# A change to a kernel

A Trainium2 kernel in raw Bass. Each change is traced through the code before it is run; then its result is given, and at the end why.

## The inputs

The reference program's inputs, by name, type and shape:

~~~text
x: float32 [2, 1024, 256]
ctx_512: float32 [2, 64, 128]
g_xattn: float32 [2]
g_ffn: float32 [2]
L0_xattn_ln1_g: float32 [256]
L0_xattn_ln1_b: float32 [256]
L0_xattn_ln2_g: float32 [256]
L0_xattn_ln2_b: float32 [256]
L0_xattn_a1_wq: float32 [16, 256, 32]
L0_xattn_a1_wk: float32 [16, 256, 32]
L0_xattn_a1_wv: float32 [16, 256, 32]
L0_xattn_a1_li1_w: float32 [512, 256]
L0_xattn_a1_li1_b: float32 [256]
L0_xattn_a1_lnx_g: float32 [256]
L0_xattn_a1_lnx_b: float32 [256]
L0_xattn_a1_lny_g: float32 [256]
L0_xattn_a1_lny_b: float32 [256]
L0_xattn_a1_ln3_g: float32 [256]
L0_xattn_a1_ln3_b: float32 [256]
L0_xattn_a1_li2_w: float32 [256, 1024]
L0_xattn_a1_li2_b: float32 [1024]
L0_xattn_a1_li3_w: float32 [1024, 256]
L0_xattn_a1_li3_b: float32 [256]
L0_xattn_a2_wq: float32 [16, 256, 32]
L0_xattn_a2_wk: float32 [16, 128, 32]
L0_xattn_a2_wv: float32 [16, 128, 32]
L0_xattn_a2_li1_w: float32 [512, 256]
L0_xattn_a2_li1_b: float32 [256]
L0_xattn_a2_lnx_g: float32 [256]
L0_xattn_a2_lnx_b: float32 [256]
L0_xattn_a2_lny_g: float32 [128]
L0_xattn_a2_lny_b: float32 [128]
L0_xattn_a2_ln3_g: float32 [256]
L0_xattn_a2_ln3_b: float32 [256]
L0_xattn_a2_li2_w: float32 [256, 1024]
L0_xattn_a2_li2_b: float32 [1024]
L0_xattn_a2_li3_w: float32 [1024, 256]
L0_xattn_a2_li3_b: float32 [256]
L0_ffn_wqkv: float32 [2, 256, 1536]
L0_ffn_q_scale: float32 [2, 64]
L0_ffn_k_scale: float32 [2, 64]
L0_ffn_wo: float32 [2, 512, 256]
L0_ffn_ln_g: float32 [2, 256]
L0_ffn_ln_b: float32 [2, 256]
L0_ffn_w1: float32 [2, 256, 1364]
L0_ffn_b1: float32 [2, 1364]
L0_ffn_w2: float32 [2, 682, 256]
L0_ffn_b2: float32 [2, 256]
L1_xattn_Wq: float32 [256, 256]
L1_xattn_bq: float32 [256]
L1_xattn_Wk: float32 [128, 256]
L1_xattn_bk: float32 [256]
L1_xattn_Wv: float32 [128, 256]
L1_xattn_bv: float32 [256]
L1_xattn_Wo: float32 [256, 256]
L1_xattn_bo: float32 [256]
L1_ffn_norm_weight: float32 [256]
L1_ffn_router_weight: float32 [16, 256]
L1_ffn_router_bias: float32 [16]
L1_ffn_fc1_weight: float32 [16, 1024, 256]
L1_ffn_fc1_bias: float32 [16, 1024]
L1_ffn_fc2_weight: float32 [16, 256, 1024]
L1_ffn_fc2_bias: float32 [16, 256]
~~~

## The kernel

This version passes the check below. Parts that the changes do not touch are left out, as marked.

~~~python
def build(nc, io, out):
    import concourse.bass as bass
    from concourse import mybir
    from collections import namedtuple
    from contextlib import ExitStack
    F32, F16, BF16, U32, I32 = mybir.dt.float32, mybir.dt.float16, mybir.dt.bfloat16, mybir.dt.uint32, mybir.dt.int32
    ALU = mybir.AluOpType
    ACT = mybir.ActivationFunctionType
    X = mybir.AxisListType.X
    P = 128
    B, N, D = io["x"].shape
    TOK = B * N
    NT = TOK // P
    TPB = N // P
    J = 4
    G = NT // J
    GW = J * P
    KD = D // P
    EPS = 1e-5
    def signals(phase, names):
        sems = []
        for n in names.split():
            sems.append(nc.alloc_semaphore(f"{phase}_{n.lstrip('@')}"))
            if not n.startswith("@"):
                nc.gpsimd.sem_inc(sems[-1], 1)
        nc.all_engine_barrier()
        return namedtuple("Signals", names.replace("@", ""))(*sems)
    def release(s):
        nc.clear_and_free_semaphores(list(s))
    stack = ExitStack()
    def sb(name, shape, dt=F32, where=None):
        return (where or stack).enter_context(nc.sbuf_tensor(name, shape, dt))
    def ps(name, shape, where, dt=F32):
        return where.enter_context(nc.psum_tensor(name, shape, dt))
    def chan(ap):
        return ap.rearrange("(k p) -> p k", p=P)
    def rows(ap):
        return ap.unsqueeze(0).to_broadcast([P, ap.shape[0]])
    with stack:
        xres = sb("xres", [P, NT, D])
        x0res = sb("x0res", [P, NT, D])
        ident = sb("ident", [P, P])
        eps = sb("eps", [P, 1])
        power = sb("power", [P, 2 * J])
        gate = sb("gate", [P, 4])
        stats = sb("stats", [P, J, 6])
        moments = sb("moments", [P, J, 2])
# ... lines 48 to 50 left out
        LN = "ln_stats ln_moments ln_std ln_rstd ln_out"
        def wait_apart(e, signal, value):
            e.wait_ge(signal, value)
            e.sem_inc(waited, 1)
        def ln_vector(e, s, n, src, dst, out=None):
# ... lines 56 to 67 left out
        def ln_scalar(a, s, n):
            a.wait_ge(s.ln_moments, 1 + n * J + J)
            a.activation(std[:, :], moments[:, :, 1], ACT.Sqrt, bias=eps[:, 0:1]).then_inc(s.ln_std, 1)
# ... lines 71 to 73 left out
            def _(sp):
                for q in range(4):
                    sp.dma_start(xres[:, q * J:(q + 1) * J, :],
                                 io["x"].rearrange("b (t p) c -> p (b t) c", p=P)[:, q * J:(q + 1) * J, :]).then_inc(s.x_in, 16)
                sp.dma_start(gate[:, 0:2], rows(io["g_xattn"])).then_inc(s.gates_in, 16)
                sp.dma_start(gate[:, 2:4], rows(io["g_ffn"])).then_inc(s.gates_in, 16)
                sp.wait_ge(s.x_in, 1 + 64)
            @block.gpsimd
            def _(pool):
                pool.memset(ident[:], 0.0).then_inc(s.zeroed, 1)
                wait_apart(pool, s.zeroed, 1 + 1)
                pool.affine_select(out=ident[:], in_=ident[:], compare_op=ALU.not_equal, fill=1.0,
                                   base=0, pattern=[[-1, P]], channel_multiplier=1).then_inc(s.ident_done, 1)
                pool.memset(eps[:], EPS).then_inc(s.eps_done, 1)
                pool.memset(power[:], -0.5).then_inc(s.eps_done, 1)
            @block.scalar
            def _(act):
                act.wait_ge(s.gates_in, 1 + 32)
                act.activation(gate[:], gate[:], ACT.Tanh).then_inc(s.tanh_done, 1)
        release(s)
        H1, _, D1 = io["L0_xattn_a1_wq"].shape
        HD = H1 * D1
        MC = HD // P
# ... lines 97 to 131 left out
        attn = ExitStack()
        ores = sb("ores", [P, B * MC, N], F32, attn)
# ... lines 134 to 189 left out
            xT = sb("xT", [P, KD, GW], F32, c)
# ... lines 191 to 254 left out
                def _(pool):
                    wait_apart(pool, s.aff_in, 1 + 96)
                    with pool.Fori(0, B, 1) as b:
                        for gg in range(G // B):
                            g = b * (G // B) + gg
                            for j in range(J):
                                wait_apart(pool, s.ln_out, 1 + g * 12 + 5 + j)
                                pool.tensor_tensor(z[:, j, :], z[:, j, :], ln1g[:], ALU.mult).then_inc(s.scaled, 1)
                                wait_apart(pool, s.scaled, 1 + g * J + j + 1)
                                pool.tensor_tensor(x0res[:, g * J + j, :], z[:, j, :], ln1b[:], ALU.add).then_inc(s.x0_done, 1)
# ... lines 265 to 321 left out
        with ExitStack() as c:
            QUAD = 4
# ... lines 324 to 327 left out
            after = sb("after", [P, P], F32, c)
# ... lines 329 to 353 left out
                def _(sp):
                    load_quad(sp, 1)
                    next_count = t1_ahead(sp, s.next_in) + x2_ahead(sp, s.next_in)
                    for quad in range(2, QUADS):
                        sp.wait_ge(s.scores, QUAD * TPB * (quad - 1))
                        load_quad(sp, quad)
                    sp.wait_ge(s.next_in, next_count)
# ... lines 361 to 453 left out
                    def exponent(n):
                        tile = n // QUAD
                        act.wait_ge(s.max_done, n + 1)
                        if n >= 3:
                            act.wait_ge(s.turned, n - 2)
                        if n % QUAD == 0 and tile >= 2:
                            act.wait_ge(s.rinv_done, tile - 1)
                        act.activation(prob[:, n % 3, :], slots[n % 4][:], ACT.Exp, bias=negmax[:, n % 4:n % 4 + 1],
                                       accum_out=rowsum[:, tile % 2, n % QUAD:n % QUAD + 1]).then_inc(s.exp_done, 1)
# ... lines 463 to 521 left out
                var = sb(phase + "var", [P, 2, J], F32, c)
# ... lines 523 to 532 left out
                        def base(g):
                            if g > 0:
                                pool.wait_ge(s.x1_done, g * 2)
                            for j in range(J):
                                pool.tensor_tensor(xb[:, j, :], x0res[:, g * J + j, :], b1[:], ALU.add).then_inc(s.base_done, 1)
# ... lines 538 to 698 left out
        def cross_attention(phase, H, DK, src, res, weights, affine, biases, scale, ahead):
            W = H * DK
            MC = W // P
# ... lines 702 to 708 left out
            with ExitStack() as c:
# ... lines 710 to 729 left out
                xT = sb(phase + "xT", [P, 2, KD, GW], F32, c)
# ... lines 731 to 751 left out
                with nc.Block() as block:
                    @block.sync
                    def _(sp):
                        sp.wait_ge(s.next_in, ahead(sp, s.next_in))
# ... lines 756 to 796 left out
                    def _(dve):
# ... lines 798 to 845 left out
                        def outputs(t):
# ... lines 847 to 849 left out
                            at = t % TPB * P
# ... lines 851 to 871 left out
                    def _(act):
                        def y_out():
                            act.wait_ge(s.y_turned, 1)
                            if affine:
                                act.activation(yT[:], sps[0][:, 0:P], ACT.Identity, bias=yaff[:, 1:2],
                                               scale=yaff[:, 0:1]).then_inc(s.yT_done, 1)
                            else:
                                act.copy(yT[:], sps[0][:, 0:P]).then_inc(s.yT_done, 1)
                        def keys():
                            act.wait_ge(s.kv_made, 1)
                            for m in range(MC):
                                if biases:
                                    act.activation(kT[:, m, :], sps[1][:, m * P:(m + 1) * P], ACT.Identity,
                                                   bias=bk[:, m:m + 1]).then_inc(s.kT_done, 1)
# ... lines 886 to 894 left out
                        def exponent(t):
                            act.wait_ge(s.prob_ready, t + 1)
                            act.activation(prob[:, t % 2, :], prob[:, t % 2, :], ACT.Exp, scale=scale).then_inc(s.exp_done, 1)
                        def inputs(t):
# ... lines 899 to 902 left out
                            if affine:
                                for k in range(KD):
                                    ins = act.activation(xT[:, g % 2, k, j * P:(j + 1) * P], zps[:, k * P:(k + 1) * P], ACT.Identity,
                                                         bias=aff[:, 1, k:k + 1], scale=aff[:, 0, k:k + 1])
# ... lines 907 to 932 left out
                    def _(pe):
# ... lines 934 to 958 left out
                        def project(n):
                            g, m = n // J, n % J
                            pe.wait_ge(s.xT_done, J * g + J)
                            if chunk(n) > 0:
                                pe.wait_ge(s.qT_done, chunk(n))
                            for k in range(KD):
                                mm = pe.matmul(qps[:], wq[:, k, m * P:(m + 1) * P], xT[:, g % 2, k, :],
                                               start=(k == 0), stop=(k == KD - 1))
                            mm.then_inc(s.q_done, 1)
# ... lines 968 to 1017 left out
        DEPTH, _, INNER3 = io["L0_ffn_wqkv"].shape
        HL, DL = INNER3 // 3 // io["L0_ffn_q_scale"].shape[1], io["L0_ffn_q_scale"].shape[1]
        INNER = HL * DL
# ... lines 1021 to 1023 left out
        def local_attention(l, ahead):
            U = 4
            LEAD_QK, LEAD_X = 3, 4
            HB = N + 1
            SHIFT = B * HB + 1
            ph = f"la{l}"
            with ExitStack() as c:
                wqkv = sb(ph + "w", [P, KD, 3, INNER], F32, c)
                wo = sb(ph + "wo", [P, INNER // P, D], F32, c)
# ... lines 1033 to 1053 left out
                rwide = sb(ph + "rw", [P, HL, DL], F32, c)
# ... lines 1055 to 1072 left out
                with nc.Block() as block:
                    @block.sync
                    def _(sp):
                        sp.dma_start(wqkv[:], io["L0_ffn_wqkv"][l].rearrange("(k p) (t n) -> p k t n", p=P, t=3)).then_inc(s.w_in, 16)
                        for n, name in enumerate(["L0_ffn_q_scale", "L0_ffn_k_scale"]):
                            sp.dma_start(scl[:, n, :], rows(io[name][l])).then_inc(s.tab_in, 16)
                        for tab, name in ((cosr, "rotary_cos"), (sinr, "rotary_sin")):
                            sp.dma_start(tab[:], io[name].rearrange("(t p) q d -> p t q d", p=P)).then_inc(s.tab_in, 16)
                        sp.dma_start(wo[:], io["L0_ffn_wo"][l].rearrange("(m p) n -> p m n", p=P)).then_inc(s.wo_in, 16)
                        sp.wait_ge(s.next_in, ahead(sp, s.next_in))
                    @block.gpsimd
                    def _(pool):
# ... lines 1085 to 1091 left out
                        pool.affine_select(out=maskf[:, 1, 0, :], in_=maskf[:, 1, 0, :], compare_op=ALU.is_ge, fill=NEG,
                                           base=0, pattern=[[1, P]], channel_multiplier=-1).then_inc(s.built2, 1)
                        for w in range(2):
                            pool.affine_select(out=maskf[:, w, 1, :], in_=maskf[:, w, 1, :], compare_op=ALU.is_ge, fill=NEG,
                                               base=0, pattern=[[-1, P]], channel_multiplier=1).then_inc(s.built2, 1)
# ... lines 1097 to 1123 left out
                    def _(dve):
# ... lines 1125 to 1165 left out
                        def row_max(t):
                            for half in range(2):
                                dve.wait_ge(s.scores, 2 * t + half + 1)
                                dve.tensor_reduce(nmax[:, half * HL // 2:(half + 1) * HL // 2],
                                                  bs[:, half * 1024:(half + 1) * 1024].rearrange("p (s t) -> p s t", t=2 * P), X, ALU.max,
                                                  negate=True).then_inc(s.max_done, 1)
# ... lines 1172 to 1212 left out
                    def _(act):
# ... lines 1214 to 1233 left out
                        def exponents(t):
# ... lines 1235 to 1237 left out
                            for half in range(2):
                                act.wait_ge(s.max_done, 2 * t + half + 1)
                                for h in heads(half):
                                    ins = act.activation(prob[:, h, :], bs[:, slot(h) * 256:(slot(h) + 1) * 256], ACT.Exp,
                                                         bias=nmax[:, slot(h):slot(h) + 1], accum_out=rsum[:, h:h + 1])
# ... lines 1243 to 1246 left out
                        def shifted(t):
                            b, at = t // TPB, t % TPB * P
# ... lines 1249 to 1267 left out
                    def _(pe):
                        pe.wait_ge(s.w_in, 16)
                        pe.wait_ge(s.built1, 5)
                        def shifted_rows(t, k):
                            at = t // TPB * HB + t % TPB * P
# ... lines 1273 to 1405 left out
        def gated_ffn(l, weights):
# ... lines 1407 to 1410 left out
            with ExitStack() as c:
# ... lines 1412 to 1418 left out
                tps = [ps(f"{ph}t{i}", [P, GW], c) for i in range(2)]
# ... lines 1420 to 1429 left out
                with nc.Block() as block:
                    @block.sync
                    def _(sp):
                        for lo, hi in ((0, 112), (112, 127)):
                            sp.dma_start(late[lo + 1:hi + 1, :, :], x0res[lo:hi, :, HALF:D]).then_inc(s.late_in, 16)
                        sp.wait_ge(s.row_zero, 1 + 1)
                        for b in range(B):
                            sp.dma_start(late[0:1, b * TPB + 1:(b + 1) * TPB, :],
                                         x0res[P - 1:P, b * TPB:(b + 1) * TPB - 1, HALF:D]).then_inc(s.late_in, 16)
                    @block.gpsimd
                    def _(pool):
                        pool.memset(late[0:1, :, :], 0.0).then_inc(s.row_zero, 1)
                        with pool.Fori(0, G, 1) as g:
                            wait_apart(pool, s.x_done, 1 + g * 2)
                            for j in range(J):
                                pool.tensor_tensor(xb[:, j, :], x0res[:, g * J + j, :], b2[:], ALU.add).then_inc(s.base_done, 1)
                    @block.vector
                    def _(dve):
                        def norm(g):
# ... lines 1449 to 1458 left out
                            for j in range(J):
                                for a, src in ((0, x0res[:, g * J + j, 0:HALF]), (1, late[:, g * J + j, :])):
                                    ins = dve.tensor_scalar(z[:, j, a * HALF:(a + 1) * HALF], src, moments[:, j, 0:1],
                                                            rstd[:, j:j + 1], ALU.subtract, ALU.mult)
                                ins.then_inc(s.ln_out, 1)
                        def step(g, more):
                            dve.wait_ge(s.p3_done, 1 + g * J)
                            for f, (f0, n) in enumerate(FCH):
                                dve.wait_ge(s.gelu_done, 1 + g * NF + f + 1)
                                dve.scalar_tensor_tensor(out=hT[0:n, f, :], in0=pa[f % 2][0:n, :], scalar=b1[0:n, 0, f:f + 1],
                                                         in1=gl[0:n, f % 2, :], op0=ALU.add, op1=ALU.mult).then_inc(s.h_done, 1)
                            if more:
                                norm(g + 1)
                            dve.wait_ge(s.base_done, 1 + g * J + J)
                            for q in range(2):
                                dve.wait_ge(s.p3_done, 1 + g * J + 2 * q + 2)
                                dve.tensor_tensor(x0res[:, bass.ds(g * J + 2 * q, 2), :], p3[q][:], xb[:, 2 * q:2 * q + 2, :],
                                                  ALU.add).then_inc(s.x_done, 1)
                            if l == DEPTH - 1:
                                dve.wait_ge(s.x_done, 1 + g * 2 + 2)
                                for j in range(J):
                                    dve.scalar_tensor_tensor(out=xres[:, g * J + j, :], in0=x0res[:, g * J + j, :],
                                                             scalar=gate[:, 2:3], in1=xres[:, g * J + j, :],
                                                             op0=ALU.mult, op1=ALU.add).then_inc(s.gated, 1)
# ... lines 1483 to 1485 left out
                    def _(act):
                        def step(g, more):
                            act.wait_ge(s.ag_done, 1 + g * NF)
                            for k in range(KD):
                                act.wait_ge(s.zT_turned, 1 + g * KD + k + 1)
                                act.activation(zT[:, k, :], tps[k][:], ACT.Identity, bias=aff[:, 1, k:k + 1],
                                               scale=aff[:, 0, k:k + 1]).then_inc(s.zT_done, 1)
                            for f, (f0, n) in enumerate(FCH):
                                act.wait_ge(s.ag_done, 1 + g * NF + f + 1)
                                act.wait_ge(s.h_done, 1 + g * NF + max(f - 1, 0))
                                act.activation(gl[0:n, f % 2, :], pg[f % 2][0:n, :], ACT.Gelu, bias=b1[0:n, 1, f:f + 1]).then_inc(s.gelu_done, 1)
                            if more:
                                ln_scalar(act, s, g + 1)
                        steps(act, lambda g: ln_scalar(act, s, g), step)
                    @block.tensor
                    def _(pe):
                        def turn(g):
                            pe.wait_ge(s.ln_out, 1 + g * J + J)
                            pe.wait_ge(s.zT_done, 1 + g * KD)
                            for k in range(KD):
                                for j in range(J):
                                    mm = pe.transpose(tps[k][:, j * P:(j + 1) * P], z[:, j, k * P:(k + 1) * P], ident[:])
                                mm.then_inc(s.zT_turned, 1)
                        def step(g, more):
                            pe.wait_ge(s.zT_done, 1 + g * KD + KD)
                            for f, (f0, n) in enumerate(FCH):
                                pe.wait_ge(s.h_done, 1 + g * NF + max(f - 1, 0))
# ... lines 1513 to 1517 left out
                            pe.wait_ge(s.h_done, 1 + g * NF + NF)
                            pe.wait_ge(s.x_done, 1 + g * 2)
# ... lines 1520 to 1524 left out
                                                   start=(f == 0), stop=(f == NF - 1))
                                mm.then_inc(s.p3_done, 1)
                        steps(pe, turn, step)
                release(s)
        H3 = 16
        D3 = D // H3
        MC3 = D // P
        x3_ctx = ExitStack()
        biases3 = (io["L1_xattn_bq"], io["L1_xattn_bk"], io["L1_xattn_bv"])
        x3_weights, x3_ahead = cross_weights("x3", D, None, None, io["L1_xattn_Wq"], io["L1_xattn_Wk"], io["L1_xattn_Wv"],
                                             biases3, x3_ctx)
        for l in range(DEPTH):
            with ExitStack() as weights_stack:
                ffn, ffn_ahead = ffn_weights(l, weights_stack)
                def next_ahead(sp, sem):
                    return ffn_ahead(sp, sem) + (x3_ahead(sp, sem) if l == DEPTH - 1 else 0)
                local_attention(l, next_ahead)
                gated_ffn(l, ffn)
        attn = ExitStack()
        ores = sb("ores3", [P, B * MC3, N], F32, attn)
        E = io["L1_ffn_router_bias"].shape[0]
        wo = sb("r_wo", [P, KD, D], F32, attn)
# ... lines 1547 to 1559 stand in the diff
        CAP = max(1, -(-TOK // E))
        ROW = D + E
        AROW = D + 1
        assert CAP == P
        token_rows = nc.dram_tensor("token_rows", (TOK, ROW), F32).ap()
        mixed = nc.dram_tensor("mixed", (TOK, AROW), F32).ap()
        moe = ExitStack()
        logitsT = sb("logitsT", [E, TOK], F32, moe)
        idxT = sb("idxT", [P, E], U32, moe)
        RING = 4
        w1e = sb("w1e", [P, RING, KD, FE], F32, moe)
        w2e = sb("w2e", [P, RING, FE // P, D], F32, moe)
# ... lines 1572 to 1702 stand in the diff
                                 io["L1_ffn_fc2_bias"].rearrange("e c -> (e c)").unsqueeze(0).to_broadcast([P, E * D])).then_inc(s.next_in, 16)
# ... lines 1704 to 1727 stand in the diff
            xe = sb("xe", [P, E, ROW], F32, c)
            xeT = sb("xeT", [P, 2, D], F32, c)
            hT = sb("hTe", [P, 2, FC, P], F32, c)
            gated = sb("gated", [P, 2, AROW], F32, c)
            bx = [ps(f"bx{i}", [P, D], c) for i in range(2)]
            bh = [ps(f"bh{i}", [P, FC, P], c) for i in range(2)]
            by = [ps(f"by{i}", [P, D], c) for i in range(2)]
            s = signals("e", "@w_in0 @w_in1 @w_in2 @w_in3 @turned @xT_done @fc1_done @gelu_done "
                        "@fc2_done @gate_done @biased @weighted @added")
            w_in = (s.w_in0, s.w_in1, s.w_in2, s.w_in3)
            x_in = [nc.alloc_semaphore(f"e_x_in{i}") for i in range(E)]
            with nc.Block() as block:
                @block.sync
                def _(sp):
                    for e in range(RING, E):
                        r = e % RING
                        sp.wait_ge(s.fc2_done, e - RING + 1)
                        sp.dma_start(w1e[:, r, :, :], io["fc1_T"][e].rearrange("(k p) f -> p k f", p=P)).then_inc(w_in[r], 16)
                        sp.dma_start(w2e[:, r, :, :], io["fc2_T"][e].rearrange("(k p) c -> p k c", p=P)).then_inc(w_in[r], 16)
                @block.gpsimd
                def _(pool):
                    for e in range(E):
                        pool.indirect_dma_start(out=xe[:, e, :], out_offset=None, in_=token_rows,
                                                in_offset=bass.IndirectOffsetOnAxis(ap=idxT[:, e:e + 1], axis=0)).then_inc(x_in[e], 16)
                    for e in range(E):
# ... lines 1753 to 1755 left out
                        pool.indirect_dma_start(out=mixed, out_offset=bass.IndirectOffsetOnAxis(ap=idxT[:, e:e + 1], axis=0),
                                                in_=gated[:, e % 2, :], in_offset=None, compute_op=ALU.add).then_inc(s.added, 16)
                    pool.wait_ge(s.added, 16 * E)
                @block.vector
                def _(dve):
                    def tokens(e):
                        dve.wait_ge(s.turned, e + 1)
                        if e >= 2:
                            dve.wait_ge(s.fc1_done, e - 1)
                        dve.tensor_copy(xeT[:, e % 2, :], bx[e % 2][:]).then_inc(s.xT_done, 1)
                    def weigh(e):
# ... lines 1767 to 1771 left out
                        dve.tensor_tensor(gated[:, e % 2, 0:D], by[e % 2][:], b2e[:, e, :], ALU.add).then_inc(s.biased, 1)
                        dve.wait_ge(s.biased, e + 1)
                        dve.tensor_scalar(gated[:, e % 2, 0:D], gated[:, e % 2, 0:D], xe[:, e, D + e:D + e + 1], None,
                                          ALU.mult).then_inc(s.weighted, 1)
                    tokens(0)
                    tokens(1)
                    for e in range(E):
                        if e + 2 < E:
# ... lines 1780 to 1782 left out
                def _(act):
                    for e in range(E):
                        act.wait_ge(s.fc1_done, e + 1)
                        if e >= 2:
                            act.wait_ge(s.fc2_done, e - 1)
                        for f in range(FC):
                            ins = act.activation(hT[:, e % 2, f, :], bh[e % 2][:, f, :], ACT.Gelu, bias=b1e[:, e, f:f + 1])
                        ins.then_inc(s.gelu_done, 1)
                @block.tensor
                def _(pe):
                    def turn(e):
                        pe.wait_ge(x_in[e], 16)
                        if e >= 2:
                            pe.wait_ge(s.xT_done, e - 1)
                        for k in range(KD):
                            mm = pe.transpose(bx[e % 2][:, k * P:(k + 1) * P], xe[:, e, k * P:(k + 1) * P], ident[:])
                        mm.then_inc(s.turned, 1)
                    def fc1(e):
                        if e >= RING:
                            pe.wait_ge(w_in[e % RING], 32 * (e // RING))
                        pe.wait_ge(s.xT_done, e + 1)
                        if e >= 2:
                            pe.wait_ge(s.gelu_done, e - 1)
                        for f in range(FC):
                            for k in range(KD):
                                mm = pe.matmul(bh[e % 2][:, f, :], w1e[:, e % RING, k, f * P:(f + 1) * P],
# ... lines 1809 to 1829 left out
        with ExitStack() as c:
            acc = sb("acc", [P, NT, AROW], F32, c)
            none = sb("none", [P, NT], F32, c)
            coef = sb("coef", [P, NT], F32, c)
# ... lines 1834 to 1838 left out
                def _(sp):
                    for g in range(G):
                        sp.dma_start(acc[:, g * J:(g + 1) * J, :],
                                     mixed.rearrange("(t p) c -> p t c", p=P)[:, g * J:(g + 1) * J, :]).then_inc(got[g], 16)
                    for g in range(G):
                        sp.wait_ge(s.x_done, 1 + g * J + J)
                        sp.dma_start(out.rearrange("b (t p) c -> p (b t) c", p=P)[:, g * J:(g + 1) * J, :],
                                     fin[:, g * J:(g + 1) * J, :]).then_inc(s.x_out, 16)
                    sp.wait_ge(s.x_out, 1 + 16 * G)
# ... lines 1848 to 1869 left out
def shape_constants(tokens=1024, dim=64, window=128):
# ... lines 1871 to 1875 left out
    base = ((half + np.float32(0.4 * dim)) / np.float32(1.4 * dim)).astype(np.float32)
    power = (t - tokens // 2) / np.float32(window // 2)
    scale = (base[None, :] ** power[:, None]).astype(np.float32)
# ... lines 1879 to 1884 left out
def kernel(**inputs):
# ... lines 1886 to 1890 left out
    for block in ("a1", "a2"):
# ... lines 1892 to 1899 left out
    arrays, io = {}, {}
    for name, a in given.items():
        arrays["in_" + name] = a
        io[name] = nc.dram_tensor("in_" + name, a.shape, mybir.dt.from_np(a.dtype), kind="ExternalInput").ap()
# ... lines 1904 to 1906 left out
~~~

## The check

Each version is built for the chip and then run in the instruction-level simulator with its race detector on. The run must end, and the outputs must be finite and agree with the reference within bounds. A version can fail by a data race, a semaphore race, a deadlock, NaN or inf, wrong values, a read of memory that it has not written, or a refusal by the build. The simulator fills memory that was never written with NaN and refuses most reads of bytes that still belong to an earlier tile.

## Change 1, to the kernel above

~~~diff
--- before.py
+++ after.py
@@ -1547,13 +1547,13 @@
         bo = sb("r_bo", [P, D], F32, attn)
         nw = sb("r_nw", [P, D], F32, attn)
         rw = sb("r_rw", [P, KD, E], F32, attn)
-        rb = sb("r_rb", [P, E], F32, attn)
+        rb = sb("r_rb", [E, 1], F32, attn)
         def router_ahead(sp, sem):
             count = dealt_rows(sp, sem, wo, io["L1_xattn_Wo"], 2 * D3)
             sp.dma_start(bo[:], rows(io["L1_xattn_bo"])).then_inc(sem, 16)
             sp.dma_start(nw[:], rows(io["L1_ffn_norm_weight"])).then_inc(sem, 16)
             sp.dma_start(rw[:], io["router_wT"].rearrange("(k p) n -> p k n", p=P)).then_inc(sem, 16)
-            sp.dma_start(rb[:], rows(io["L1_ffn_router_bias"])).then_inc(sem, 16)
+            sp.dma_start(rb[:], io["L1_ffn_router_bias"].unsqueeze(1)).then_inc(sem, 16)
             return count + 64
         cross_attention("x3", H3, D3, lambda t: xres[:, t, :], ores, x3_weights, False, biases3, D3 ** -0.5, router_ahead)
         FE = io["L1_ffn_fc1_bias"].shape[1]
@@ -1572,131 +1572,43 @@
         b1e = sb("b1e", [P, E, FE // P], F32, moe)
         b2e = sb("b2e", [P, E, D], F32, moe)
         with ExitStack() as c:
-            y = sb("r_y", [P, J, D], F32, c)
-            h = sb("r_h", [P, J, D], F32, c)
-            junk = sb("r_junk", [P, D], F32, c)
-            ms = sb("r_ms", [P, J], F32, c)
-            rms = sb("r_rms", [P, J], F32, c)
+            gbo = sb("r_gbo", [P, D], F32, c)
+            stat = sb("r_stat", [P, J, 6], F32, c)
+            mom = sb("r_mom", [P, 2, J, 2], F32, c)
+            var = sb("r_var", [P, J], F32, c)
+            share = sb("r_share", [P, J], F32, c)
+            rstd1 = sb("r_rstd", [P, J], F32, c)
             rrms = sb("r_rr", [P, J], F32, c)
-            row = sb("r_row", [P, J, ROW], F32, c)
+            coef = sb("r_coef", [P, 2, J], F32, c)
+            h = sb("r_h", [P, 2, J, D], F32, c)
+            row = sb("r_row", [P, 2, J, ROW], F32, c)
             xT = sb("r_xT", [P, KD, GW], F32, c)
-            lg = sb("r_lg", [P, J, E], F32, c)
             top = sb("r_top", [P, J], F32, c)
             ex = sb("r_ex", [P, J, E], F32, c)
             den = sb("r_den", [P, J], F32, c)
             rden = sb("r_rden", [P, J], F32, c)
             zero = sb("r_zero", [P, AROW], F32, c)
+            best = sb("best", [E, 8], F32, c)
+            where8 = sb("where8", [E, 8], U32, c)
+            chosen = sb("chosen", [E, CAP], F32, c)
             tps = [ps(f"r_t{i}", [P, GW], c) for i in range(2)]
-            p1 = [ps(f"r_p{i}", [P, 2, D], c) for i in range(2)]
+            p1 = [ps(f"r_p{i}", [P, 2, D], c) for i in range(4)]
             plg = ps("r_lgps", [P, J, E], c)
             plt = ps("r_ltps", [E, GW], c)
-            s = signals("r", LN + " zeroed mixed_zero p1_done y_done x_done squared "
-                        "rms_done rrms_done xn_done xn_turned xT_done lg_done lg_ready top_done shifted exp_done den_done "
-                        "rden_done probs_done lgT_done lgT_out rows_out")
+            s = signals("r", "@zeroed @mixed_zero @gbo_done @base_done @p1_done @x_done @stats @moments @var_done @rstd_done @ratio1 @ratio2 "
+                        "@ratio_eps @rrms_done @coef_done @h_done @row_done @row_turned @xT_done @lgT_done @lgT_out @lg_turned "
+                        "@top_done @shifted @exp_done @den_done @rden_done @probs_done @rows_out "
+                        "@next_in @best_done @found @kept @removed @turned @idx_done")
             with nc.Block() as block:
                 @block.sync
                 def _(sp):
-                    sp.wait_ge(s.zeroed, 1 + 1)
+                    sp.wait_ge(s.zeroed, 1)
                     sp.dma_start(mixed.rearrange("(t p) c -> p t c", p=P),
                                  zero[:].unsqueeze(1).to_broadcast([P, NT, AROW])).then_inc(s.mixed_zero, 16)
-                    with sp.Fori(0, G, 1) as g:
-                        sp.wait_ge(s.probs_done, 1 + g + 1)
-                        sp.dma_start(token_rows.rearrange("(t p) c -> p t c", p=P)[:, bass.ts(g, J), :], row[:]).then_inc(s.rows_out, 16)
-                    sp.wait_ge(s.rows_out, 1 + 16 * G)
-                    sp.wait_ge(s.mixed_zero, 1 + 16)
-                @block.gpsimd
-                def _(pool):
-                    pool.memset(zero[:], 0.0).then_inc(s.zeroed, 1)
-                @block.vector
-                def _(dve):
-                    with dve.Fori(0, G, 1) as g:
-                        for q in range(2):
-                            dve.wait_ge(s.p1_done, 1 + g * J + 2 * q + 2)
-                            dve.tensor_tensor(y[:, 2 * q:2 * q + 2, :], p1[q][:], bo[:].unsqueeze(1).to_broadcast([P, 2, D]),
-                                              ALU.add).then_inc(s.y_done, 1)
-                        dve.wait_ge(s.y_done, 1 + g * 2 + 2)
-                        for j in range(J):
-                            dve.scalar_tensor_tensor(out=xres[:, g * J + j, :], in0=y[:, j, :], scalar=gate[:, 1:2],
-                                                     in1=xres[:, g * J + j, :], op0=ALU.mult, op1=ALU.add).then_inc(s.x_done, 1)
-                        wait_apart(dve, s.x_done, 1 + g * J + J)
-                        ln_vector(dve, s, g, lambda j: xres[:, g * J + j, :], lambda j: h[:, j, :])
-                        dve.wait_ge(s.rms_done, 1 + g + 1)
-                        dve.reciprocal(rrms[:], rms[:]).then_inc(s.rrms_done, 1)
-                        dve.wait_ge(s.rrms_done, 1 + g + 1)
-                        dve.wait_ge(s.rows_out, 1 + g * 16)
-                        for j in range(J):
-                            dve.scalar_tensor_tensor(out=row[:, j, 0:D], in0=h[:, j, :], scalar=rrms[:, j:j + 1],
-                                                     in1=nw[:], op0=ALU.mult, op1=ALU.mult).then_inc(s.xn_done, 1)
-                        dve.wait_ge(s.lg_done, 1 + g + 1)
-                        dve.wait_ge(s.lgT_done, 1 + g)
-                        dve.tensor_tensor(lg[:], plg[:], rb[:].unsqueeze(1).to_broadcast([P, J, E]), ALU.add).then_inc(s.lg_ready, 1)
-                        dve.wait_ge(s.lg_ready, 1 + g + 1)
-                        dve.tensor_reduce(top[:], lg[:], X, ALU.max, negate=True).then_inc(s.top_done, 1)
-                        dve.wait_ge(s.top_done, 1 + g + 1)
-                        dve.tensor_tensor(ex[:], lg[:], top[:].unsqueeze(2).to_broadcast([P, J, E]), ALU.add).then_inc(s.shifted, 1)
-                        dve.wait_ge(s.exp_done, 1 + g + 1)
-                        dve.tensor_reduce(den[:], ex[:], X, ALU.add).then_inc(s.den_done, 1)
-                        dve.wait_ge(s.den_done, 1 + g + 1)
-                        dve.reciprocal(rden[:], den[:]).then_inc(s.rden_done, 1)
-                        dve.wait_ge(s.rden_done, 1 + g + 1)
-                        dve.tensor_tensor(row[:, :, D:ROW], ex[:], rden[:].unsqueeze(2).to_broadcast([P, J, E]), ALU.mult).then_inc(s.probs_done, 1)
-                @block.scalar
-                def _(act):
-                    with act.Fori(0, G, 1) as g:
-                        ln_scalar(act, s, g)
-                        for j in range(J):
-                            act.wait_ge(s.ln_out, 1 + g * J + j + 1)
-                            if j > 0:
-                                act.wait_ge(s.squared, 1 + g * J + j)
-                            act.activation(junk[:], h[:, j, :], ACT.Square, accum_out=ms[:, j:j + 1]).then_inc(s.squared, 1)
-                        act.wait_ge(s.squared, 1 + g * J + J)
-                        act.activation(rms[:], ms[:], ACT.Sqrt, bias=eps[:, 0:1], scale=1.0 / D).then_inc(s.rms_done, 1)
-                        act.wait_ge(s.lg_done, 1 + g)
-                        for k in range(KD):
-                            act.wait_ge(s.xn_turned, 1 + g * KD + k + 1)
-                            act.copy(xT[:, k, :], tps[k][:]).then_inc(s.xT_done, 1)
-                        act.wait_ge(s.shifted, 1 + g + 1)
-                        act.activation(ex[:], ex[:], ACT.Exp).then_inc(s.exp_done, 1)
-                        act.wait_ge(s.lgT_done, 1 + g + 1)
-                        act.copy(logitsT[:, bass.ts(g, GW)], plt[:]).then_inc(s.lgT_out, 1)
-                @block.tensor
-                def _(pe):
                     for g in range(G):
-                        pe.wait_ge(s.y_done, 1 + g * 2)
-                        for j in range(J):
-                            for k in range(KD):
-                                t = g * J + j
-                                mm = pe.matmul(p1[j // 2][:, j % 2, :], ores[:, t // TPB * MC3 + k, t % TPB * P:(t % TPB + 1) * P], wo[:, k, :],
-                                               start=(k == 0), stop=(k == KD - 1))
-                            mm.then_inc(s.p1_done, 1)
-                        pe.wait_ge(s.xn_done, 1 + g * J + J)
-                        pe.wait_ge(s.xT_done, 1 + g * KD)
-                        for k in range(KD):
-                            for j in range(J):
-                                mm = pe.transpose(tps[k][:, j * P:(j + 1) * P], row[:, j, k * P:(k + 1) * P], ident[:])
-                            mm.then_inc(s.xn_turned, 1)
-                        pe.wait_ge(s.xT_done, 1 + g * KD + KD)
-                        pe.wait_ge(s.lg_ready, 1 + g)
-                        for j in range(J):
-                            for k in range(KD):
-                                mm = pe.matmul(plg[:, j, :], xT[:, k, j * P:(j + 1) * P], rw[:, k, :],
-                                               start=(k == 0), stop=(k == KD - 1))
-                        mm.then_inc(s.lg_done, 1)
-                        pe.wait_ge(s.lg_ready, 1 + g + 1)
-                        pe.wait_ge(s.lgT_out, 1 + g)
-                        for j in range(J):
-                            mm = pe.transpose(plt[:, j * P:(j + 1) * P], lg[:, j, :], ident[:])
-                        mm.then_inc(s.lgT_done, 1)
-            release(s)
-        with ExitStack() as c:
-            best = sb("best", [E, 8], F32, c)
-            where8 = sb("where8", [E, 8], U32, c)
-            chosen = sb("chosen", [E, CAP], F32, c)
-            pidx = ps("pidx", [P, E], c)
-            s = signals("top", "next_in best_done found kept removed turned idx_done")
-            with nc.Block() as block:
-                @block.sync
-                def _(sp):
+                        sp.wait_ge(s.probs_done, g + 1)
+                        sp.dma_start(token_rows.rearrange("(t p) c -> p t c", p=P)[:, g * J:(g + 1) * J, :],
+                                     row[:, g % 2, :, :]).then_inc(s.rows_out, 16)
                     with nc.allow_non_contiguous_dma(reason="biases by channel"):
                         sp.dma_start(b1e[:], io["L1_ffn_fc1_bias"].rearrange("e (k p) -> p e k", p=P)).then_inc(s.next_in, 16)
                     sp.dma_start(b2e[:].rearrange("p e c -> p (e c)"),
@@ -1704,24 +1616,178 @@
                     for r in range(RING):
                         sp.dma_start(w1e[:, r, :, :], io["fc1_T"][r].rearrange("(k p) f -> p k f", p=P)).then_inc(s.next_in, 16)
                         sp.dma_start(w2e[:, r, :, :], io["fc2_T"][r].rearrange("(k p) c -> p k c", p=P)).then_inc(s.next_in, 16)
-                    sp.wait_ge(s.next_in, 1 + 32 + 32 * RING)
+                    sp.wait_ge(s.rows_out, 16 * G)
+                    sp.wait_ge(s.mixed_zero, 16)
+                    sp.wait_ge(s.next_in, 32 + 32 * RING)
+                @block.gpsimd
+                def _(pool):
+                    def base(g):
+                        for j in range(J):
+                            pool.tensor_tensor(xres[:, g * J + j, :], xres[:, g * J + j, :], gbo[:], ALU.add).then_inc(s.base_done, 1)
+                    def coefficients(g):
+                        pool.wait_ge(s.moments, g * J + J)
+                        pool.tensor_scalar(var[:], mom[:, g % 2, :, 1], EPS, None, ALU.add).then_inc(s.var_done, 1)
+                        pool.wait_ge(s.var_done, g + 1)
+                        pool.tensor_tensor(rstd1[:], var[:], power[:, 0:J], ALU.pow).then_inc(s.rstd_done, 1)
+                        pool.wait_ge(s.rstd_done, g + 1)
+                        pool.tensor_tensor(share[:], mom[:, g % 2, :, 1], rstd1[:], ALU.mult).then_inc(s.ratio1, 1)
+                        pool.wait_ge(s.ratio1, g + 1)
+                        pool.tensor_tensor(share[:], share[:], rstd1[:], ALU.mult).then_inc(s.ratio2, 1)
+                        pool.wait_ge(s.ratio2, g + 1)
+                        pool.tensor_scalar(share[:], share[:], EPS, None, ALU.add).then_inc(s.ratio_eps, 1)
+                        pool.wait_ge(s.ratio_eps, g + 1)
+                        pool.tensor_tensor(rrms[:], share[:], power[:, 0:J], ALU.pow).then_inc(s.rrms_done, 1)
+                        pool.wait_ge(s.rrms_done, g + 1)
+                        if g >= 2:
+                            pool.wait_ge(s.row_done, (g - 1) * J)
+                        pool.tensor_tensor(coef[:, g % 2, :], rstd1[:], rrms[:], ALU.mult).then_inc(s.coef_done, 1)
+                    pool.wait_ge(s.gbo_done, 1)
+                    base(0)
+                    pool.memset(zero[:], 0.0).then_inc(s.zeroed, 1)
+                    base(1)
+                    for g in range(G):
+                        coefficients(g)
+                        if g + 2 < G:
+                            base(g + 2)
                 @block.vector
                 def _(dve):
-                    with dve.Fori(0, CAP // 8, 1) as r:
-                        wait_apart(dve, s.removed, 1 + r)
+                    def advance(g):
+                        for j in range(J):
+                            t = g * J + j
+                            dve.wait_ge(s.p1_done, t + 1)
+                            dve.wait_ge(s.base_done, t + 1)
+                            dve.scalar_tensor_tensor(out=xres[:, t, :], in0=p1[g % 2 * 2 + j // 2][:, j % 2, :], scalar=gate[:, 1:2],
+                                                     in1=xres[:, t, :], op0=ALU.mult, op1=ALU.add).then_inc(s.x_done, 1)
+                        for j in range(J):
+                            dve.wait_ge(s.x_done, g * J + j + 1)
+                            dve.bn_stats(stat[:, j, :], xres[:, g * J + j, :]).then_inc(s.stats, 1)
+                        if g >= 2:
+                            dve.wait_ge(s.coef_done, g - 1)
+                        for j in range(J):
+                            dve.wait_ge(s.stats, g * J + j + 1)
+                            dve.bn_aggr(mom[:, g % 2, j, :], stat[:, j, :]).then_inc(s.moments, 1)
+                        if g >= 2:
+                            dve.wait_ge(s.row_done, (g - 1) * J)
+                        for j in range(J):
+                            dve.wait_ge(s.moments, g * J + j + 1)
+                            dve.scalar_tensor_tensor(out=h[:, g % 2, j, :], in0=xres[:, g * J + j, :], scalar=mom[:, g % 2, j, 0:1],
+                                                     in1=nw[:], op0=ALU.subtract, op1=ALU.mult).then_inc(s.h_done, 1)
+                    def shift(g):
+                        dve.wait_ge(s.lg_turned, g + 1)
+                        dve.tensor_reduce(top[:], plg[:], X, ALU.max, negate=True).then_inc(s.top_done, 1)
+                        dve.wait_ge(s.top_done, g + 1)
+                        if g > 0:
+                            dve.wait_ge(s.probs_done, g)
+                        dve.tensor_tensor(ex[:], plg[:], top[:].unsqueeze(2).to_broadcast([P, J, E]), ALU.add).then_inc(s.shifted, 1)
+                    def share_out(g):
+                        dve.wait_ge(s.exp_done, g + 1)
+                        dve.tensor_reduce(den[:], ex[:], X, ALU.add).then_inc(s.den_done, 1)
+                        dve.wait_ge(s.den_done, g + 1)
+                        dve.reciprocal(rden[:], den[:]).then_inc(s.rden_done, 1)
+                        dve.wait_ge(s.rden_done, g + 1)
+                        if g >= 2:
+                            dve.wait_ge(s.rows_out, (g - 1) * 16)
+                        dve.wait_ge(s.row_done, g * J + J)
+                        dve.tensor_tensor(row[:, g % 2, :, D:ROW], ex[:], rden[:].unsqueeze(2).to_broadcast([P, J, E]),
+                                          ALU.mult).then_inc(s.probs_done, 1)
+                    dve.tensor_scalar(gbo[:], bo[:], gate[:, 1:2], None, ALU.mult).then_inc(s.gbo_done, 1)
+                    advance(0)
+                    advance(1)
+                    for g in range(G):
+                        shift(g)
+                        if g + 2 < G:
+                            advance(g + 2)
+                        share_out(g)
+                    dve.wait_ge(s.lgT_out, G)
+                    for r in range(CAP // 8):
+                        if r > 0:
+                            dve.wait_ge(s.removed, r)
                         dve.max(best[:], logitsT[:]).then_inc(s.best_done, 1)
-                        wait_apart(dve, s.best_done, 1 + r + 1)
-                        wait_apart(dve, s.kept, 1 + r)
+                        dve.wait_ge(s.best_done, r + 1)
+                        if r > 0:
+                            dve.wait_ge(s.kept, r)
                         dve.max_index(where8[:], best[:], logitsT[:]).then_inc(s.found, 1)
-                        wait_apart(dve, s.found, 1 + r + 1)
-                        dve.match_replace(logitsT[:], best[:], logitsT[:], -3.4028235e38).then_inc(s.removed, 1)
-                        dve.tensor_copy(chosen[:, bass.ts(r, 8)], where8[:]).then_inc(s.kept, 1)
-                    dve.wait_ge(s.turned, 1 + 1)
-                    dve.tensor_copy(idxT[:], pidx[:]).then_inc(s.idx_done, 1)
+                        dve.wait_ge(s.found, r + 1)
+                        if r + 1 < CAP // 8:
+                            dve.match_replace(logitsT[:], best[:], logitsT[:], -3.4028235e38).then_inc(s.removed, 1)
+                        dve.tensor_copy(chosen[:, r * 8:(r + 1) * 8], where8[:]).then_inc(s.kept, 1)
+                    dve.wait_ge(s.turned, 1)
+                    dve.tensor_copy(idxT[:], plg[:, 0, :]).then_inc(s.idx_done, 1)
+                @block.scalar
+                def _(act):
+                    def rows_ready(g):
+                        act.wait_ge(s.coef_done, g + 1)
+                        if g >= 2:
+                            act.wait_ge(s.rows_out, (g - 1) * 16)
+                        for j in range(J):
+                            act.wait_ge(s.h_done, g * J + j + 1)
+                            act.activation(row[:, g % 2, j, 0:D], h[:, g % 2, j, :], ACT.Copy,
+                                           scale=coef[:, g % 2, j:j + 1]).then_inc(s.row_done, 1)
+                    def turned_rows(g):
+                        if g > 0:
+                            act.wait_ge(s.lgT_done, g)
+                        for k in range(KD):
+                            act.wait_ge(s.row_turned, g * KD + k + 1)
+                            act.copy(xT[:, k, :], tps[k][:]).then_inc(s.xT_done, 1)
+                    def biased(g):
+                        act.wait_ge(s.lgT_done, g + 1)
+                        act.activation(logitsT[:, g * GW:(g + 1) * GW], plt[:], ACT.Identity, bias=rb[:, 0:1]).then_inc(s.lgT_out, 1)
+                    def exponent(g):
+                        act.wait_ge(s.shifted, g + 1)
+                        act.activation(ex[:], ex[:], ACT.Exp).then_inc(s.exp_done, 1)
+                    for g in range(G):
+                        rows_ready(g)
+                        if g > 0:
+                            exponent(g - 1)
+                        turned_rows(g)
+                        biased(g)
+                    exponent(G - 1)
                 @block.tensor
                 def _(pe):
-                    pe.wait_ge(s.kept, 1 + CAP // 8)
-                    pe.transpose(pidx[:], chosen[:], ident[0:E, 0:E]).then_inc(s.turned, 1)
+                    def project(g):
+                        if g >= 2:
+                            pe.wait_ge(s.x_done, (g - 1) * J)
+                        for j in range(J):
+                            t = g * J + j
+                            at = t % TPB * P
+                            for k in range(KD):
+                                mm = pe.matmul(p1[g % 2 * 2 + j // 2][:, j % 2, :], ores[:, t // TPB * MC3 + k, at:at + P], wo[:, k, :],
+                                               start=(k == 0), stop=(k == KD - 1))
+                            mm.then_inc(s.p1_done, 1)
+                    def turn_rows(g):
+                        pe.wait_ge(s.row_done, g * J + J)
+                        if g > 0:
+                            pe.wait_ge(s.xT_done, g * KD)
+                        for k in range(KD):
+                            for j in range(J):
+                                mm = pe.transpose(tps[k][:, j * P:(j + 1) * P], row[:, g % 2, j, k * P:(k + 1) * P], ident[:])
+                            mm.then_inc(s.row_turned, 1)
+                    def route(g):
+                        pe.wait_ge(s.xT_done, g * KD + KD)
+                        if g > 0:
+                            pe.wait_ge(s.lgT_out, g)
+                        for k in range(KD):
+                            mm = pe.matmul(plt[:], rw[:, k, :], xT[:, k, :], start=(k == 0), stop=(k == KD - 1))
+                        mm.then_inc(s.lgT_done, 1)
+                    def turn_logits(g):
+                        pe.wait_ge(s.lgT_out, g + 1)
+                        if g > 0:
+                            pe.wait_ge(s.shifted, g)
+                        for j in range(J):
+                            at = g * GW + j * P
+                            mm = pe.transpose(plg[:, j, :], logitsT[:, at:at + P], ident[0:E, 0:E])
+                        mm.then_inc(s.lg_turned, 1)
+                    project(0)
+                    project(1)
+                    for g in range(G):
+                        turn_rows(g)
+                        route(g)
+                        turn_logits(g)
+                        if g + 2 < G:
+                            project(g + 2)
+                    pe.wait_ge(s.kept, CAP // 8)
+                    pe.wait_ge(s.shifted, G)
+                    pe.transpose(plg[:, 0, :], chosen[:], ident[0:E, 0:E]).then_inc(s.turned, 1)
             release(s)
         with ExitStack() as c:
             FC = FE // P
~~~

### Trace

1. The diff, in order.
 - `rb` goes from [P,E] broadcast to [E,1], loaded through `unsqueeze(1)`.
 - The two blocks "r" and "top" merge into one. New SBUF: `gbo`, `stat`, `mom`, `var`, `share`, `rstd1`, `coef`, two-slot `h` and `row`. `y`, `junk`, `ms`, `rms` and `lg` go.
 - PSUM: `p1` goes from 2 to 4 tiles; `pidx` goes, replaced by `plg[:, 0, :]`.
 - Semaphores become "@" names that count from 0.
 - SP: row DMAs are unrolled with slot `g % 2`, followed by the bias and expert loads, then the final waits.
 - Pool: `base`, `coefficients`, `zero`.
 - DVE: `advance`, `shift`, `share_out`, and an unrolled top-k.
 - ACT: `rows_ready`, `turned_rows`, `biased`, `exponent`.
 - PE: `project`, `turn_rows`, `route`, `turn_logits`, and the last transpose.

2. Sizes. `tps` holds two tiles indexed by k, so KD = 2 and D = 256. `CAP == P` ties E to TOK/128 = NT. The printed shape constants suggest N = 1024; with B = 2 that gives NT = 16, G = 4, E = 16. The traces below use G = 4.

3. Do the PSUM tiles fit? Two `tps` of 512 fp32 take a bank each. Four `p1` of 2*256*4 = 2048 bytes take exactly a bank each. `plg` takes one and `plt` one: 8 of 8. The preceding phases use their own contexts, so the count fits. SBUF grows by roughly 5 KiB in this context, and the total cannot be formed from the printed lines.

4. `rb`: E partitions, one value each. ACT reads `plt` [E,512] with `bias=rb[:, 0:1]` on the same partitions. The load is counted in `count + 64`, still four DMAs. The operand shapes agree.

5. The arithmetic: x = p1*gate + (xres + bo*gate), which equals the old sum. The mean square after LN is var*rstd², computed as `share`; adding EPS and taking the power -0.5 gives rrms. `coef` = rstd*rrms multiplies (x-mean)*nw. The values agree with the old path. `route` yields logits already transposed, with the bias added by ACT, and `turn_logits` turns them back.

6. Pool hazards: each dependent op waits on its producer (`var_done`, `rstd_done`, `ratio1`, `ratio2`, `ratio_eps`, `rrms_done`). For `coef[:, g % 2]` at g=2, the wait `row_done` 4 covers ACT's four reads of group 0. `mom` at g=2 waits `coef_done` 1, after which Pool has read slot 0. No overwrite is left open there.

7. Deadlock? DVE runs advance 0, advance 1, shift 0, advance 2, share 0, shift 1, advance 3, share 1, shift 2, share 2, and the same for 3.
 - shift 0 needs `lg_turned` 1. PE reaches it after `row_done` 4, `xT_done` 2 and `lgT_out` 1. ACT supplies all three before its g=1 work.
 - advance 2 needs `p1_done` up to 12, from project 2 directly after turn_logits 0, and `base_done` 12, from Pool after coefficients 0.
 - share 0 needs `exp_done` 1. ACT runs rows_ready 1 first, which needs `coef_done` 2, hence moments 8 from advance 1, and `h_done` 8, also from advance 1.
 - rows_ready 3 needs `coef_done` 4, hence moments 16 from advance 3, and `rows_out` 32 from share 1. Both precede shift 2.
 The chain runs to the end.

8. Can `rows_out >= 16` be met by a mixture of row DMAs 0 and 1? The Trainium skill's page "DMA: Bandwidth & Descriptors" warns that two in-flight DMAs on one semaphore can fill each other's count. ACT waits for 16 in rows_ready 2, ahead of `exponent(1)`. DMA 1 needs `probs_done` 2, which needs `exp_done` 2, which comes from that later exponent. So DMA 1 is not issued until DMA 0 has landed. Likewise 32 in rows_ready 3 precedes exponent 2 and DMA 2. The last wait is for the full 64. No semaphore race arises.

9. `row` slots: ACT's rewrite at g=2 follows that DMA wait, and PE's reads of slot 0 ended before `row_turned` 2, which ACT saw. DVE's probability columns wait for `row_done` g*4+4, so SP's single wait on `probs_done` covers both halves of the row.

10. `h`, `xT`, `ex`, `plt`: guarded by `row_done` (g-1)*J, `lgT_done` g, `probs_done` g and `lgT_out` g respectively. `plg` is rewritten only after `shifted` g, when both DVE reads are over; the final transpose waits for `shifted` G.

11. Top-k: `max` waits for `lgT_out` 4. PE's last read of `logitsT` finished before `lg_turned` 4, which DVE passed in shift 3. In the rounds, `removed` r, `best_done` r+1, `found` r+1 and `kept` r order everything. The skipped last `match_replace` has no reader after it.

12. Now `p1`. PE writes `p1[g % 2 * 2 + j // 2][:, j % 2, :]` and increments `p1_done` after each j. For g=0, j=0 is bytes 0..1023 of bank p1[0], and j=1 is bytes 1024..2047 of the same bank. The old reader waited `1 + g * J + 2 * q + 2`, both halves. The new one waits `dve.wait_ge(s.p1_done, t + 1)`. At t=0 it is released by count 1, while PE goes straight on to j=1 with no wait between.

13. Does another line hold DVE back? `base_done` t+1 comes from Pool and does not depend on PE's j=1. PE's only guard is `x_done` (g-1)*J for g>=2, covering the older tenants. At g=2, DVE leaves shift 0 and waits for `p1_done` 9; PE increments to 9 after tile 8, then writes tile 9 in the same bank and all four quadrants while DVE reads tile 8. The same holds for j=2 against j=3 in p1[1], and in every group.

14. The skill's page "PSUM — Partial Sum Buffer" says a TensorE write and a VectorE read in one bank and quadrant collide even on disjoint columns, and asks for guarding by bank. The bytes are disjoint, so this is a bank conflict, not an overlapping access. The `start` flag of j=1 clears bits only, so tile 0's data is not erased.

15. Weighing: deadlock, DMA counts, slots and values hold. The unordered pair in `p1` remains, first met at group 0, between DVE's `scalar_tensor_tensor` of an even j and PE's matmuls of j+1. The forecast is a PSUM bank conflict reported as a data race. The doubt is whether the detector counts disjoint columns of one bank.

Verdict before the run: it fails with a data race (chance of passing: 27 in 100).

### Result

The version failed with a data race.

~~~text
PsumBankConflict: PSUM bank conflict (core 0): DVE READ(r_p0) and the earlier PE WRITE(r_p0) both use PSUM bank 2, partitions 0-31, and nothing orders them: the earlier instruction is PE instruction #7040 and engine DVE is only synchronized with PE instructions through #7038.
Prior Instruction I-20219 :  PE Matmult out=[dt.float32@r_p0_set+256:[[512, 128], [1, 256]]] in=[dt.float32@r_wo_set+256:[[512, 128], [1, 256]], dt.float32@ores3_set+1152:[[4096, 128], [1, 128]]] start_tensor_calc=False stop_tensor_calc=True tile_size=(128, 128) tile_position=(0, 0)  update:S[r_p1_done]++1
Current Instruction I-19816 : DVE TensorScalarPtr wait:S[r_base_done]>=1 out=[dt.float32@xres_set:[[4096, 128], [1, 256]]] in=[dt.float32@r_p0_set:[[512, 128], [1, 256]], dt.float32@gate_set+1:[[4, 128], [1, 1]], dt.float32@xres_set:[[4096, 128], [1, 256]]] op0=AluOpType.mult reverse0=False op1=AluOpType.add reverse1=False apply_transpose=False is_tensor_scalar_addr=False is_scalar_tensor_tensor=True is_tensor_tensor_scan=False negate_second_output=False  update:S[r_x_done]++1
~~~

## Trying a fix

Steps 12 to 14 found this: the READ(r_p0) is DVE's `scalar_tensor_tensor` at g=0, j=0; PE #7040, at column offset 256, is the last matmul of j=1, in the same bank 2. DVE is ordered only through #7038, where `p1_done` reaches 1. The wait must cover both halves.

~~~diff
--- before.py
+++ after.py
@@ -1655,5 +1655,5 @@
                         for j in range(J):
                             t = g * J + j
-                            dve.wait_ge(s.p1_done, t + 1)
+                            dve.wait_ge(s.p1_done, g * J + j // 2 * 2 + 2)
                             dve.wait_ge(s.base_done, t + 1)
                             dve.scalar_tensor_tensor(out=xres[:, t, :], in0=p1[g % 2 * 2 + j // 2][:, j % 2, :], scalar=gate[:, 1:2],
~~~

The counts awaited become 2, 2, 4, 4 within a group, so DVE reads a bank only after both its tiles are written; `x_done` already guards reuse. PE raises both counts inside one `project(g)` with no wait between, so no cycle is added, and no space changes. `plg`, `plt` and `tps` are read after their whole bank is written. A second fault that the first hid remains possible, for instance in the left-out lines. Chance of passing: 86 in 100.

The patched version passed the check.

The run confirms that waiting for both tiles of a bank removes the conflict and that no second fault lay behind it under this check; the patched version was not run on a chip. The patch cures the fault: DVE now starts after the group's last PE write into the bank. It gives up only the overlap of an even tile's read with PE's next tile. The printed lines show no other place to mend.

## Why change 1 failed

The rule comes from the Trainium skill's page "PSUM — Partial Sum Buffer": two engines may not use one bank and quadrant unordered, even on disjoint columns. Before the change, the wait `1 + g * J + 2 * q + 2`, on a semaphore that started at 1, covered both tiles of the shared bank.

A chip is exposed as well: that page describes `PSUM_COLLISION` and mostly wrong data for colliding readers when the accesses overlap in time.

The trace in hindsight. The forecast was right. Steps 12 and 13 decided it and hold: they named the pair that the message prints and showed that neither `base_done` nor `x_done` separates it. The 4096-element partition rows of `ores3` in the message bear out step 2: B*N = 2048, so G = 4 and E = 16. Step 2 took the token count from the printed shape constants and B as an assumption, and step 3 left the SBUF total open; the build accepted it. The result settles the doubt of step 15: the checker does count disjoint columns of one bank. The failing run stopped before the later even tiles of step 13; the patched version covers them too.

To carry over. When a wait on matmul output is made finer, check whether other PE writes go to the same PSUM bank and quadrant; each of them must be ordered before the read or after it, even where it writes other columns.
